# Graph attention layer with layernorm, masked softmax, projected values and residual add

A Trainium2 kernel in raw Bass, and a series of changes to it. Each change is traced through the code, then its result is given.

The kernel handles graphs in groups of four (`GB`): groups 0 and 1 use whole products, later groups use seven half-size products per matrix, and a `Fori` over four unrolled periods runs the steady state from group 3 on. Pool computes layernorm scales, operand sums and low parts; the Scalar engine makes high parts, copies and exponentials; Vector does statistics, masks, softmax reductions, low parts and the residual add; the PE does every matmul into PSUM banks. The sync engine loads `x` and `adj`, transposes the high and low parts into `hT_hi` and `hT_lo`, and stores the output from `x_sb`. The buffers of the high and low parts of h and its sums have two slots by group parity, `x_sb` has four. All ordering is by hand: instructions increment counting semaphores, and consumers wait for counts computed from the group number.

## The inputs

The reference program's inputs, by name, type and shape:

~~~text
x: float32 [64, 128, 512]
adj: int32 [64, 128, 128]
L0_gnn_weight: float32 [512, 512]
L0_gnn_wq: float32 [512, 512]
L0_gnn_wk: float32 [512, 512]
~~~

## The kernel

This version passes the check below. Parts that the changes do not touch are left out, as marked.

~~~python
import concourse.bass as bass
from concourse import mybir
from contextlib import ExitStack
def graph_attention_kernel(nc, x, adj, weight, wq, wk, out):
    F32, F16, BF16, I32 = mybir.dt.float32, mybir.dt.float16, mybir.dt.bfloat16, mybir.dt.int32
    ALU = mybir.AluOpType
    ACT = mybir.ActivationFunctionType
    AX = mybir.AxisListType
    B, N, D = x.shape
    K = D // N
    GB = 4
    G = B // GB
    HG, HD, HK = GB // 2, D // 2, K // 2
    UNROLL = 4
    LAST = G - 1
    FIRST = 2
    LOOPED = FIRST + 1
    TURNS = (LAST - 2 - LOOPED) // UNROLL
    REST = range(LOOPED + TURNS * UNROLL, LAST)
    SCALE_STEPS = 12
    KEY_SCALED, QUERY_SCALED, M_SCALED, W_SCALED = 3, 6, 7, 11
    W_SHIFT = 12
    WARM = 6
    PARTS = (2, 3)
    EPS = 1e-5
    H_SCALE = 2.0 ** 10
    W_TOP = 2.0 ** 13
    T_SCALE = 2.0 ** 15 / (H_SCALE * D * W_TOP)
    P_SCALE = 2.0 ** 14
    EXP_MASK = 0x7F800000
    INV_BITS = float(0x7F000000)
    assert N == 128 and D == 512 and B % GB == 0 and TURNS > 1 and len(REST) >= 2 and LAST % 2
    def later(g):
        return not (isinstance(g, int) and g == 0)
# ... lines 35 to 37 left out
    OPERANDS = {N_P1: ((0, 0), (0, 0)), N_P2: ((0, 1), (1, 0)), N_P3: (S4, (1, 1)), N_P4: ((1, 1), T4),
                N_P5: (S1, T1), N_P6: (S2, T2), N_P7: (S3, T3)}
    def made(g, n):
        return 7 * g + (n - 7 * FIRST)
# ... lines 42 to 45 left out
    def done(g, n):
        return 2 * g + (n - 2 * FIRST)
    def sums(g, n):
        return 4 * g + (n - 4 * FIRST)
    def whole(g, n):
        return 4 * g + n
# ... lines 52 to 55 left out
    with ctx:
        def sb(name, shape, dt):
            return ctx.enter_context(nc.sbuf_tensor(name, shape, dt))
        def pb(name, shape, dt):
            return ctx.enter_context(nc.psum_tensor(name, shape, dt))
        def sem(name):
            return ctx.enter_context(nc.semaphore(name))
# ... lines 63 to 121 left out
        W, QUERY, KEY = range(3)
        w_scale, key_scale, query_scale = (scale_of[:, i:i + 1] for i in (W, KEY, QUERY))
        m_factor = W_TOP / (4 * D)
        M_BACK = m_factor / 2.0 ** (2 * W_SHIFT)
# ... lines 126 to 137 left out
        TA, TB, TE, VA, VB, VE, FREE = range(7)
        M_BANK = [bank[k][:] for k in range(K)]
        def t_bank(g):
            return [bank[k][:] for k in (TB, TE, FREE, TA)] if g == 1 else M_BANK
        def v_bank(g):
            return [bank[k][:] for k in ((TB, TE, TA, FREE) if g == 1 else (VB, VE, FREE, TA))]
        def out_bank(g):
            if isinstance(g, int) and g == 0:
                return [bank[VB][:], bank[VE][:], bank[VA][:], s_flat]
            if isinstance(g, int) and g == LAST:
                return [bank[TB][:], bank[TE][:], bank[TA][:], bank[FREE][:]]
            return [bank[FREE][:], s_flat, bank[TA][:], bank[FREE][:]]
# ... lines 150 to 220 left out
        mask_made = sem("mask_made")
        maskT_landed = [sem(f"maskT_landed{s}") for s in range(2)]
        scores_filled = sem("scores_filled")
        max_found = sem("max_found")
        shift_made = sem("shift_made")
        scores_read = sem("scores_read")
        exp_made = sem("exp_made")
        sum_scaled = sem("sum_scaled")
        inv_made = sem("inv_made")
        p_hi_made = sem("p_hi_made")
        p_split = sem("p_split")
        def turn(i, j):
            return i * (UNROLL // 2) + (j + 1) // 2
        def sum_turn(i, j):
            return i * (UNROLL // 2) + j // 2
        block = ctx.enter_context(nc.Block())
        @block.sync
        def _(sp):
            def load_x(g):
                sp.dma_start(x_sb[:, g % UNROLL], x_dram[:, g * GB:(g + 1) * GB, :]).then_inc(x_loaded[g % UNROLL], 16)
            def load_adj(g):
                sp.dma_start(adj_sb[:, g % 2], adj_dram[:, g * GB:(g + 1) * GB, :]).then_inc(adj_loaded[g % 2], 16)
            def transpose_mask(g):
                s = g % 2
                sp.wait_ge(mask_made, g + 1)
                if g >= 2:
                    sp.wait_ge(scores_read, g - 1)
                sp.dma_start_transpose(maskT[:, s], mask[:, s].rearrange("p b m -> p (b m)")).then_inc(maskT_landed[s], 16)
# ... lines 249 to 255 left out
            def transpose_part(dst, src, s, f, landed):
                sp.dma_start_transpose(dst[:, s, f:f + GB].rearrange("p b k n -> p (b k) n"),
                                       src[:, s, f:f + GB].rearrange("p b d -> p (b d)")).then_inc(landed[s], 16)
            def transpose_h(g):
                if g >= 2:
                    sp.wait_ge(scores_filled, g - 1)
                sp.wait_ge(h_hi_made, GB * (g + 1))
                transpose_part(hT_hi, hn_hi, g % 2, 0, hT_landed)
                sp.wait_ge(h_split, GB * (g + 1))
                transpose_part(hT_lo, hn_lo, g % 2, 0, hT_landed)
            def transpose_sums(g):
                sp.wait_ge(s_hi_made, sums(g, 4))
                transpose_part(hT_hi, hn_hi, g % 2, GB, sT_landed)
                sp.wait_ge(s_split, sums(g, 4))
                transpose_part(hT_lo, hn_lo, g % 2, GB, sT_landed)
            def store(g):
                for b in range(GB):
                    sp.wait_ge(out_read, GB * g + b + 1)
                    sp.dma_start(out_dram[:, g * GB + b:g * GB + b + 1, :],
                                 x_sb[:, g % UNROLL, b:b + 1]).then_inc(stored[g % UNROLL], 16)
            def period(g):
                if g + 1 < G:
                    transpose_h(g + 1)
                    transpose_sums(g + 1)
                store(g - 1)
                if g + 3 < G:
                    sp.wait_ge(stored[(g - 1) % UNROLL], 16 * GB * ((g - 1) // UNROLL + 1))
                    load_x(g + 3)
                if g + 1 < G:
                    transpose_mask(g + 1)
                if g + 3 < G:
                    load_adj(g + 3)
            for r in (0, 2):
                sp.dma_start(wk_sb[:, r], wk[r * N:(r + 1) * N, :]).then_inc(wk_loaded[r], 16)
            for r in range(K):
                sp.dma_start(wq_sb[:, r], wq[r * N:(r + 1) * N, :]).then_inc(wq_loaded[r], 16)
            for b in (0, HG):
                sp.dma_start(x_sb[:, 0, b:b + HG], x_dram[:, b:b + HG, :]).then_inc(x0_loaded[b // HG], 16)
# ... lines 294 to 323 left out
        def _(pool):
# ... lines 325 to 346 left out
            def layernorm_scales(g):
                pool.wait_ge(meanvar_made, GB * g + GB)
                pool.wait_ge(h_made, GB * g)
                nc.gpsimd.tensor_tensor(var_eps[:], mean_var[:, :, 1], eps[:], ALU.add).then_inc(ln_step, 1)
                nc.gpsimd.tensor_tensor(neg_mean[:], mean_var[:, :, 0], minus_one[:], ALU.mult).then_inc(ln_step, 1)
                pool.wait_ge(ln_step, 4 * g + 10)
                nc.gpsimd.tensor_tensor(inv_std[:], var_eps[:], minus_half[:], ALU.pow).then_inc(ln_step, 1)
                pool.wait_ge(ln_step, 4 * g + 11)
                nc.gpsimd.tensor_tensor(rstd[:], inv_std[:], h_scale[:], ALU.mult).then_inc(ln_step, 1)
                pool.wait_ge(ln_step, 4 * g + 12)
                nc.gpsimd.tensor_tensor(shift[:], neg_mean[:], rstd[:], ALU.mult).then_inc(rstd_made, 1)
            def lo_of_h(g, s, b):
                pool.wait_ge(h_hi_made, GB * g + b + 1)
                nc.gpsimd.tensor_tensor(hn_lo[:, s, b], h[:, b], hn_hi[:, s, b], ALU.subtract).then_inc(h_split, 1)
            def quadrant(p, q):
                return h[:, HG * p:HG * (p + 1), HD * q:HD * (q + 1)]
# ... lines 363 to 365 left out
            def sum_s3(g):
                nc.gpsimd.tensor_tensor(s32[:, S3], quadrant(0, 0), quadrant(1, 0), ALU.subtract).then_inc(s_made, 1)
            def sum_s2(g):
                pool.wait_ge(s_made, sums(g, 1))
                nc.gpsimd.tensor_tensor(s32[:, S2], s32[:, S1], quadrant(0, 0), ALU.subtract).then_inc(s_made, 1)
            def sum_s4(g):
                pool.wait_ge(s_made, sums(g, 3))
                nc.gpsimd.tensor_tensor(s32[:, S4], quadrant(0, 1), s32[:, S2], ALU.subtract).then_inc(s_made, 1)
            def lo_of_sum(g, s, n, f):
                pool.wait_ge(s_hi_made, sums(g, n + 1))
                low = hn_lo[:, s, GB + f].rearrange("p (b d) -> p b d", b=HG)
                high = hn_hi[:, s, GB + f].rearrange("p (b d) -> p b d", b=HG)
                nc.gpsimd.tensor_tensor(low, s32[:, f], high, ALU.subtract).then_inc(s_split, 1)
            def sums_of_h(g, s):
                lo_of_h(g, s, 0)
                lo_of_h(g, s, 1)
                sum_s1(g)
                sum_s3(g)
                lo_of_h(g, s, 2)
                lo_of_h(g, s, 3)
                sum_s2(g)
                sum_s4(g)
            def lows_of_sums(g, s, scales=None):
                for n, f in enumerate((S1, S3, S2, S4)):
                    if n == 3 and scales is not None:
                        layernorm_scales(scales)
                    lo_of_sum(g, s, n, f)
            def period(g, j):
                layernorm_scales(g + 2)
                sums_of_h(g + 2, j % 2)
                lows_of_sums(g + 2, j % 2)
            pool.wait_ge(consts_made, 5)
            def lo_of_wk(k):
                pool.wait_ge(wk_scaled_made, k + 1)
                pool.wait_ge(wk_hi_made, k + 1)
                nc.gpsimd.tensor_tensor(wk_lo[:, k], wk_scaled[:, k], wk_hi[:, k], ALU.subtract).then_inc(wk_lo_pool, 1)
            lo_of_wk(0)
            lo_of_wk(1)
# ... lines 404 to 408 left out
            pool.wait_ge(w_split, K)
            nc.gpsimd.tensor_tensor(wt32[:, T1], w_sb[:, 0:HK, HD:], w_sb[:, 0:HK, :HD], ALU.subtract).then_inc(wt_summed, 1)
            nc.gpsimd.tensor_tensor(wt32[:, T3], w_sb[:, HK:, HD:], w_sb[:, 0:HK, HD:], ALU.subtract).then_inc(wt_summed, 1)
            first_scales(1, 0)
            pool.wait_ge(wt_summed, 1)
            nc.gpsimd.tensor_tensor(wt32[:, T2], w_sb[:, HK:, HD:], wt32[:, T1], ALU.subtract).then_inc(wt_summed, 1)
            pool.wait_ge(wt_summed, 3)
            nc.gpsimd.tensor_tensor(wt32[:, T4], w_sb[:, HK:, :HD], wt32[:, T2], ALU.subtract).then_inc(wt_summed, 1)
            first_scales(1, 1)
            for b in range(GB):
                lo_of_h(1, 1, b)
            layernorm_scales(2)
            pool.wait_ge(m_copied, K)
            nc.gpsimd.tensor_tensor(mt32[:, T1], m32[:, 0:HK, HD:], m32[:, 0:HK, :HD], ALU.subtract).then_inc(mt_summed, 1)
            nc.gpsimd.tensor_tensor(mt32[:, T3], m32[:, HK:, HD:], m32[:, 0:HK, HD:], ALU.subtract).then_inc(mt_summed, 1)
            pool.wait_ge(mt_summed, 1)
            nc.gpsimd.tensor_tensor(mt32[:, T2], m32[:, HK:, HD:], mt32[:, T1], ALU.subtract).then_inc(mt_summed, 1)
            pool.wait_ge(mt_summed, 3)
            nc.gpsimd.tensor_tensor(mt32[:, T4], m32[:, HK:, :HD], mt32[:, T2], ALU.subtract).then_inc(mt_summed, 1)
            lo_of_h(2, 0, 0)
            lo_of_h(2, 0, 1)
            sum_s1(2)
            sum_s3(2)
            lo_of_h(2, 0, 2)
            lo_of_h(2, 0, 3)
            sum_s2(2)
            sum_s4(2)
            lows_of_sums(2, 0, scales=3)
            sums_of_h(3, 1)
            lows_of_sums(3, 1, scales=FIRST + 2)
            sums_of_h(FIRST + 2, FIRST % 2)
            lows_of_sums(FIRST + 2, FIRST % 2)
            with pool.Fori(0, TURNS) as i:
                for j in range(LOOPED, LOOPED + UNROLL):
                    period(i * UNROLL + j, j)
            for g in REST:
                if g + 2 < G:
                    period(g, g)
            pool.wait_ge(inv_made, G)
            nc.gpsimd.tensor_tensor(last_p32, exps[:], row_inv[:].unsqueeze(2).to_broadcast([N, GB, N]),
                                    ALU.mult).then_inc(last_p, 1)
            pool.wait_ge(out_filled, GB * LAST)
            pool.wait_ge(last_p, 1)
            for c in (slice(0, 2), slice(2, 3), slice(3, 4)):
                pool.wait_ge(p_hi_made, GB * LAST + c.stop)
                nc.gpsimd.tensor_tensor(p_lo[:, c], last_p32[:, c], p_hi[:, c],
                                        ALU.subtract).then_inc(p_split, c.stop - c.start)
            for f in range(2):
                pool.wait_ge(out_scaled, f + 1)
# ... lines 458 to 460 left out
        def _(act):
            for r in (1, 3):
                act.dma_start(wk_sb[:, r], wk[r * N:(r + 1) * N, :]).then_inc(wk_loaded[r], 16)
            def normalise_h(g, s, b):
                act.wait_ge(rstd_made, 2 * g + 1 + b // HG if isinstance(g, int) and g < 2 else g + 3)
                if isinstance(g, int) and g <= FIRST:
                    if g > 0:
# ... lines 468 to 479 left out
            def hi_of_sum(g, s, n, f):
                act.wait_ge(s_made, sums(g, n + 1))
                nc.scalar.activation(hn_hi[:, s, GB + f].rearrange("p (b d) -> p b d", b=HG), s32[:, f],
                                     ACT.Copy).then_inc(s_hi_made, 1)
            def t_quadrant(p, q):
                return tT_hi[:, HK * q:HK * (q + 1), HG * p:HG * (p + 1), :]
            def v_quadrant(p, q):
                return v_hi[:, HG * p:HG * (p + 1), HD * q:HD * (q + 1)]
# ... lines 488 to 497 left out
            def copy_p5_t(g):
                act.wait_ge(t_filled, made(g, N_P5))
                nc.scalar.activation(p5_t, bank[TE][:], ACT.Copy).then_inc(t_copied, 1)
            def copy_p1_v(g):
                act.wait_ge(v_filled, made_v(g, N_P1))
                act.wait_ge(v_split, 4 * g)
                nc.scalar.activation(bank[VB][:], bank[VA][:], ACT.Copy).then_inc(v_copied, 1)
            def copy_p5_v(g):
                act.wait_ge(v_filled, made_v(g, N_P5))
                nc.scalar.activation(p5_v, bank[VE][:], ACT.Copy).then_inc(v_copied, 1)
            def hi_of_t11(g):
                act.wait_ge(scores_filled, g)
                act.wait_ge(t_filled, made(g, N_P2))
                nc.scalar.activation(t_quadrant(0, 0), t_view(bank[TA][:]), ACT.Copy, scale=T_SCALE).then_inc(t_hi, 1)
# ... lines 512 to 517 left out
            def hi_of_t21(g):
                act.wait_ge(t_filled, made(g, N_P4))
                nc.scalar.activation(t_quadrant(1, 0), t_view(bank[TB][:]), ACT.Copy, scale=T_SCALE).then_inc(t_hi, 1)
            def hi_of_v11(g):
                act.wait_ge(out_filled, GB * g)
                act.wait_ge(v_filled, made_v(g, N_P2))
                nc.scalar.activation(v_quadrant(0, 0), v_view(bank[VA][:]), ACT.Copy, scale=T_SCALE).then_inc(v_hi_made, 1)
            def hi_of_v22(g):
                act.wait_ge(v_summed, done(g, 2))
                nc.scalar.activation(v_quadrant(1, 1), v_view(c22_v), ACT.Copy, scale=T_SCALE).then_inc(v_hi_made, 1)
            def hi_of_v12(g):
                act.wait_ge(v_filled, made_v(g, N_P3))
                nc.scalar.activation(v_quadrant(0, 1), v_view(bank[VE][:]), ACT.Copy, scale=T_SCALE).then_inc(v_hi_made, 1)
            def hi_of_v21(g):
                act.wait_ge(v_filled, made_v(g, N_P4))
                nc.scalar.activation(v_quadrant(1, 0), v_view(bank[VB][:]), ACT.Copy, scale=T_SCALE).then_inc(v_hi_made, 1)
            def exponentials(g):
                act.wait_ge(shift_made, g + 1)
                if later(g):
                    act.wait_ge(p_split, GB * g)
                    act.wait_ge(sum_scaled, g)
                for b in range(GB):
                    nc.scalar.activation(exps[:, b], alpha[:, b], ACT.Exp, bias=shift_max[:, b:b + 1], scale=s_unscale[:],
                                         accum_out=row_sum[:, b:b + 1]).then_inc(exp_made, 1)
            def hi_of_whole_v(g, b):
                act.wait_ge(whole_v, whole(g, b + 1))
                if later(g):
                    act.wait_ge(out_filled, GB * g)
                nc.scalar.activation(v_hi[:, b], v_bank(g)[b], ACT.Copy, scale=T_SCALE).then_inc(v_hi_made, 1)
            def hi_of_whole_t(g, c):
                act.wait_ge(whole_t, whole(g, c + 1))
                if later(g):
                    act.wait_ge(scores_filled, g)
                nc.scalar.activation(tT_hi[:, c], t_bank(g)[c].rearrange("p (b n) -> p b n", b=GB), ACT.Copy,
                                     scale=T_SCALE).then_inc(t_hi, 1)
            def hi_of_p(g, graphs=range(GB)):
                act.wait_ge(inv_made, g + 1)
                if later(g):
                    act.wait_ge(out_filled, GB * g)
                for b in graphs:
                    nc.scalar.activation(p_hi[:, b], exps[:, b], ACT.Copy, scale=row_inv[:, b:b + 1]).then_inc(p_hi_made, 1)
            def period(i, j, nxt2=True):
                g = i * UNROLL + j
                s2 = (j + 2) % UNROLL
                def hi_of_h2(b):
                    hi_of_h(g + 2, j % 2, b, turn(i, j), sum_turn(i, j))
                copy_p1_t(g)
                if isinstance(g, int) and g == FIRST:
                    hi_of_sum(3, 1, 0, S1)
                    exponentials(g - 1)
                    copy_p5_t(g)
                    hi_of_p(g - 1)
                    copy_p1_v(g)
                    hi_of_sum(3, 1, 1, S3)
                    hi_of_t11(g)
                    copy_p5_v(g)
                    hi_of_sum(3, 1, 2, S2)
                    hi_of_sum(3, 1, 3, S4)
                else:
                    exponentials(g - 1)
                    copy_p5_t(g)
                    copy_p1_v(g)
                    copy_p5_v(g)
                    hi_of_p(g - 1)
                    hi_of_t11(g)
                if nxt2:
                    normalise_h(g + 2, s2, 0)
                    normalise_h(g + 2, s2, 1)
                    hi_of_h2(0)
                    normalise_h(g + 2, s2, 2)
                hi_of_v11(g)
                if nxt2:
                    hi_of_h2(1)
                    normalise_h(g + 2, s2, 3)
                    hi_of_h2(2)
                hi_of_t22(g)
                hi_of_t12(g)
                if nxt2:
                    hi_of_h2(3)
                    hi_of_sum(g + 2, j % 2, 0, S1)
                    hi_of_sum(g + 2, j % 2, 1, S3)
                hi_of_t21(g)
                hi_of_v22(g)
                hi_of_v12(g)
                if nxt2:
                    hi_of_sum(g + 2, j % 2, 2, S2)
                hi_of_v21(g)
                if nxt2:
                    hi_of_sum(g + 2, j % 2, 3, S4)
# ... lines 607 to 713 left out
            copy_p1_v(LAST)
            hi_of_p(LAST - 1)
            hi_of_t11(LAST)
            copy_p5_v(LAST)
            hi_of_t22(LAST)
            hi_of_t12(LAST)
            hi_of_t21(LAST)
            exponentials(LAST)
            hi_of_v11(LAST)
            hi_of_p(LAST, range(HG + 1))
            hi_of_v12(LAST)
            hi_of_v22(LAST)
            hi_of_p(LAST, range(HG + 1, GB))
            hi_of_v21(LAST)
            act.wait_ge(s_split, sums(LAST, 4))
            act.wait_ge(out_filled, GB * LAST + 2)
            for f in range(2):
                cols = slice(HD * f, HD * (f + 1))
                nc.scalar.activation(last_out[:, cols], out_bank(LAST)[1][:, cols], ACT.Copy,
                                     scale=out_unscale[:]).then_inc(out_scaled, 1)
            act.wait_ge(out_read, B - 1)
            act.dma_start(out_dram[:, B - 1, :HD], x_sb[:, LAST % UNROLL, GB - 1, :HD]).then_inc(stored[LAST % UNROLL], 16)
        @block.vector
        def _(vec):
            def stats(g, s, loads, b):
                if b == 0:
                    vec.wait_ge(x_loaded[s], 16 * (loads - (s == 0)))
                    if later(g):
                        vec.wait_ge(rstd_made, 2 if isinstance(g, int) and g == 1 else g + 2)
                nc.vector.bn_stats(raw_stats[:, b], x_sb[:, s, b]).then_inc(stats_taken, 1)
            def mean_variance(g, b):
                nc.vector.bn_aggr(mean_var[:, b], raw_stats[:, b]).then_inc(meanvar_made, 1)
            def t_quadrant(dst, p, q):
                return dst[:, HK * q:HK * (q + 1), HG * p:HG * (p + 1), :]
            def v_quadrant(dst, p, q):
                return dst[:, HG * p:HG * (p + 1), HD * q:HD * (q + 1)]
            def lo_of_t(g, n, src, p, q):
                vec.wait_ge(t_hi, 4 * g + n + 1)
                nc.vector.scalar_tensor_tensor(t_quadrant(tT_lo, p, q), src.rearrange("p (c b n) -> p c b n", c=HK, b=HG),
                                               T_SCALE, t_quadrant(tT_hi, p, q), ALU.mult, ALU.subtract).then_inc(t_split, 1)
            def lo_of_v(g, n, src, p, q):
                vec.wait_ge(v_hi_made, 4 * g + n + 1)
                nc.vector.scalar_tensor_tensor(v_quadrant(v_lo, p, q), src.rearrange("p (b d) -> p b d", b=HG),
                                               T_SCALE, v_quadrant(v_hi, p, q), ALU.mult, ALU.subtract).then_inc(v_split, 1)
            def sum_x_t(g):
                vec.wait_ge(t_filled, made(g, N_P6))
                vec.wait_ge(t_copied, done(g, 2))
                nc.vector.tensor_tensor(bank[TE][:], bank[TB][:], p5_t, ALU.add).then_inc(t_summed, 1)
            def sum_c22_t(g):
                vec.wait_ge(t_filled, made(g, N_P7))
                nc.vector.tensor_tensor(c22_t, bank[TB][:], p5_t, ALU.add).then_inc(t_summed, 1)
            def sum_x_v(g):
                vec.wait_ge(v_filled, made_v(g, N_P6))
                vec.wait_ge(v_copied, done(g, 2))
                nc.vector.tensor_tensor(bank[VE][:], bank[VB][:], p5_v, ALU.add).then_inc(v_summed, 1)
            def sum_c22_v(g):
                vec.wait_ge(v_filled, made_v(g, N_P7))
                nc.vector.tensor_tensor(c22_v, bank[VB][:], p5_v, ALU.add).then_inc(v_summed, 1)
            def make_mask(g, s, loads):
                vec.wait_ge(adj_loaded[s], 16 * loads)
                if not isinstance(g, int) or g > 1:
                    vec.wait_ge(maskT_landed[s], 16 * (loads - 1))
                nc.vector.tensor_scalar(mask[:, s], adj_sb[:, s], 0.0, None, ALU.not_equal).then_inc(mask_made, 1)
            def softmax_shift(g, s, loads):
                vec.wait_ge(scores_filled, g + 1)
                vec.wait_ge(maskT_landed[s], 16 * loads)
                if later(g):
                    vec.wait_ge(exp_made, GB * g)
                nc.vector.scalar_tensor_tensor(alpha[:], s_bank[:], 0.0, maskT[:, s], ALU.max,
                                               ALU.mult).then_inc(scores_read, 1)
                vec.wait_ge(scores_read, g + 1)
                nc.vector.tensor_reduce(row_max[:], alpha[:], AX.X, ALU.max).then_inc(max_found, 1)
                vec.wait_ge(max_found, g + 1)
                nc.vector.tensor_scalar(shift_max[:], row_max[:], s_unscale[:], -1.0, ALU.mult,
                                        ALU.mult).then_inc(shift_made, 1)
            def softmax_sum(g):
                vec.wait_ge(exp_made, GB * g + GB)
                nc.vector.tensor_scalar(row_sum_s[:], row_sum[:], 1.0 / P_SCALE, None,
                                        ALU.mult).then_inc(sum_scaled, 1)
                vec.wait_ge(sum_scaled, g + 1)
                if later(g):
                    vec.wait_ge(p_hi_made, GB * g)
                nc.vector.reciprocal(row_inv[:], row_sum_s[:]).then_inc(inv_made, 1)
            def lo_of_p(g):
                for b in range(GB):
                    vec.wait_ge(p_hi_made, GB * g + b + 1)
                    nc.vector.scalar_tensor_tensor(p_lo[:, b], exps[:, b], row_inv[:, b:b + 1], p_hi[:, b], ALU.mult,
                                                   ALU.subtract).then_inc(p_split, 1)
            def residual(g, s, b):
                vec.wait_ge(out_filled, GB * g + b + 1)
                nc.vector.scalar_tensor_tensor(x_sb[:, s, b], out_bank(g)[b], out_unscale[:], x_sb[:, s, b],
                                               ALU.mult, ALU.add).then_inc(out_read, 1)
            def lo_of_whole_v(g, b):
                vec.wait_ge(v_hi_made, GB * g + b + 1)
                nc.vector.scalar_tensor_tensor(v_lo[:, b], v_bank(g)[b], T_SCALE, v_hi[:, b], ALU.mult,
                                               ALU.subtract).then_inc(v_split, 1)
            def lo_of_whole_t(g, c):
                vec.wait_ge(t_hi, K * g + c + 1)
                nc.vector.scalar_tensor_tensor(tT_lo[:, c], t_bank(g)[c].rearrange("p (b n) -> p b n", b=GB), T_SCALE,
                                               tT_hi[:, c], ALU.mult, ALU.subtract).then_inc(t_split, 1)
            def lo_of_mt(f):
                vec.wait_ge(mt_hi_made, f + 1)
                nc.vector.tensor_tensor(mt_lo[:, f], mt32[:, f], mt_hi[:, f], ALU.subtract).then_inc(mt_split, 1)
            def period(i, j, nxt=True, nxt2=True):
                g = i * UNROLL + j
                def stats2(b):
                    stats(g + 2, (j + 2) % UNROLL, i + (j + 2) // UNROLL + 1, b)
                if isinstance(g, int) and g == FIRST:
                    softmax_shift(1, 1, 1)
                    lo_of_whole_v(1, 3)
                    lo_of_mt(2)
                    softmax_sum(1)
                    lo_of_mt(3)
                    lo_of_p(1)
                    stats2(0)
                    stats2(1)
                    lo_of_t(g, 0, bank[TA][:], 0, 0)
                    sum_x_t(g)
                    stats2(2)
                    stats2(3)
                    vec.wait_ge(stats_taken, GB * (g + 2) + GB)
                    for b in range(GB):
                        mean_variance(g + 2, b)
                    residual(1, 1, 0)
                    sum_x_v(g)
                else:
                    softmax_shift(g - 1, (j + 1) % 2, i * (UNROLL // 2) + (j + 1) // 2)
                    if nxt2:
                        stats2(0)
                        stats2(1)
                    softmax_sum(g - 1)
                    if nxt2:
                        stats2(2)
                        stats2(3)
                        vec.wait_ge(stats_taken, GB * (g + 2) + GB)
                    if nxt:
                        make_mask(g + 1, (j + 1) % 2, i * (UNROLL // 2) + (j + 1) // 2 + 1)
                    if nxt2:
                        for b in range(GB):
                            mean_variance(g + 2, b)
                    lo_of_p(g - 1)
                    lo_of_t(g, 0, bank[TA][:], 0, 0)
                    sum_x_t(g)
                    sum_x_v(g)
                    residual(g - 1, (j - 1) % UNROLL, 0)
                for b in range(1, GB):
                    residual(g - 1, (j - 1) % UNROLL, b)
                if isinstance(g, int) and g == FIRST:
                    make_mask(3, 1, 2)
                sum_c22_t(g)
                lo_of_v(g, 0, bank[VA][:], 0, 0)
                sum_c22_v(g)
                lo_of_t(g, 1, c22_t, 1, 1)
                lo_of_t(g, 2, bank[TE][:], 0, 1)
                lo_of_t(g, 3, bank[TB][:], 1, 0)
                lo_of_v(g, 1, c22_v, 1, 1)
                lo_of_v(g, 2, bank[VE][:], 0, 1)
                lo_of_v(g, 3, bank[VB][:], 1, 0)
            def stats_first(b):
                if b % HG == 0:
                    vec.wait_ge(x0_loaded[b // HG], 16)
                nc.vector.bn_stats(raw_stats[:, b], x_sb[:, 0, b]).then_inc(stats_taken, 1)
                vec.wait_ge(stats_taken, b + 1)
                mean_variance(0, b)
# ... lines 878 to 881 left out
            def lo_of_wt(f):
                vec.wait_ge(wt_hi_made, f + 1)
                nc.vector.scalar_tensor_tensor(wt_lo[:, f], wt32[:, f], w_scale, wt_hi[:, f], ALU.mult,
                                               ALU.subtract).then_inc(wt_split, 1)
            def weight_max(w, dst):
                nc.vector.tensor_reduce(dst, w, AX.X, ALU.max, apply_absolute_value=True).then_inc(w_maxed, 1)
            nc.vector.memset(alpha[:, 0:2], 0.0).then_inc(alpha_zeroed, 1)
            def top(i):
# ... lines 890 to 950 left out
            for k in range(K):
                vec.wait_ge(w_hi_made, k + 1)
                nc.vector.scalar_tensor_tensor(w_lo[:, k], w_sb[:, k], w_scale, w_hi[:, k], ALU.mult,
                                               ALU.subtract).then_inc(w_split, 1)
            nc.vector.tensor_scalar(out_unscale[:], pow2[:, W:W + 1], 1.0 / (P_SCALE * H_SCALE * T_SCALE * 2.0 ** W_SHIFT), None,
                                    ALU.mult).then_inc(scale_step, 1)
            stats_all(1, 1, 0)
            stats_all(1, 1, 1)
            for k in range(K):
                vec.wait_ge(m_hi_made, k + 1)
                nc.vector.scalar_tensor_tensor(m_lo[:, k], M_BANK[k], m_scale[:] if k not in PARTS else M_BACK, m_hi[:, k], ALU.mult,
                                               ALU.subtract).then_inc(m_split, 1)
            stats_all(1, 1, 2)
            stats_all(1, 1, 3)
# ... lines 965 to 973 left out
            lo_of_whole_t(0, 2)
            lo_of_whole_t(0, 3)
            lo_of_wt(0)
            lo_of_wt(1)
            lo_of_whole_v(0, 3)
            vec.wait_ge(scale_step, SCALE_STEPS)
            softmax_shift(0, 0, 1)
            lo_of_wt(2)
            softmax_sum(0)
            lo_of_p(0)
            lo_of_whole_t(1, 0)
            lo_of_whole_t(1, 1)
            stats_all(3, 3, 0)
            stats_all(3, 3, 1)
            lo_of_whole_t(1, 2)
            stats_all(3, 3, 2)
            stats_all(3, 3, 3)
            lo_of_whole_t(1, 3)
            for b in range(GB):
# ... lines 993 to 999 left out
            lo_of_whole_v(1, 2)
            period(0, FIRST)
            with vec.Fori(0, TURNS) as i:
                for j in range(LOOPED, LOOPED + UNROLL):
                    period(i + j // UNROLL, j % UNROLL)
            for g in REST:
                period(g // UNROLL, g % UNROLL, nxt=g + 1 < G, nxt2=g + 2 < G)
            softmax_shift(LAST - 1, (LAST - 1) % 2, (LAST - 1) // 2 + 1)
            softmax_sum(LAST - 1)
            lo_of_p(LAST - 1)
            sum_x_t(LAST)
            lo_of_t(LAST, 0, bank[TA][:], 0, 0)
            sum_c22_t(LAST)
            lo_of_t(LAST, 1, c22_t, 1, 1)
            lo_of_t(LAST, 2, bank[TE][:], 0, 1)
            for b in range(HG):
                residual(LAST - 1, (LAST - 1) % UNROLL, b)
            lo_of_t(LAST, 3, bank[TB][:], 1, 0)
            for b in range(HG, GB):
# ... lines 1019 to 1024 left out
            for r in range(HG):
                vec.wait_ge(v_hi_made, 4 * LAST + 2)
                nc.vector.scalar_tensor_tensor(v_lo[:, r, HD:], bank[VE][:, r * HD:(r + 1) * HD], T_SCALE,
                                               v_hi[:, r, HD:], ALU.mult, ALU.subtract).then_inc(v_split, 1)
            lo_of_v(LAST, 2, c22_v, 1, 1)
            for r in range(HG):
                vec.wait_ge(v_hi_made, 4 * LAST + 4)
                nc.vector.scalar_tensor_tensor(v_lo[:, HG + r, :HD], bank[VB][:, r * HD:(r + 1) * HD], T_SCALE,
                                               v_hi[:, HG + r, :HD], ALU.mult, ALU.subtract).then_inc(v_split, 1)
            for b in (0, 2):
                residual(LAST, LAST % UNROLL, b)
            for f in range(2):
                vec.wait_ge(out_filled, B + f)
                o = x_sb[:, LAST % UNROLL, GB - 1, HD * f:HD * (f + 1)]
                nc.vector.scalar_tensor_tensor(o, last_half[f], out_unscale[:], o,
                                               ALU.mult, ALU.add).then_inc(out_read, 1)
        @block.tensor
        def _(pe):
# ... lines 1043 to 1050 left out
            def product_t(s, n, dst, first):
                a, b = OPERANDS[n]
                ah, al = left(hT_hi, s, a), left(hT_lo, s, a)
                bh, bl = right(m_hi, mt_hi, b), right(m_lo, mt_lo, b)
                for c in range(HK):
                    o = dst[:, c * HD:(c + 1) * HD].rearrange("p (b n) -> p b n", b=HG)
                    cols = slice(c * N, (c + 1) * N)
                    for k in range(HK):
                        nc.tensor.matmul(o, bh[:, k, cols], ah[:, :, k], start=first and c == 0 and k == 0, stop=False,
                                         skip_group_check=True)
                        nc.tensor.matmul(o, bh[:, k, cols], al[:, :, k], start=False, stop=False, skip_group_check=True)
                        last = nc.tensor.matmul(o, bl[:, k, cols], ah[:, :, k], start=False, stop=k == HK - 1,
                                                skip_group_check=True)
                last.then_inc(t_filled, 1)
            def product_v(s, n, dst, first):
                a, b = OPERANDS[n]
                ah, al = left(hT_hi, s, a), left(hT_lo, s, a)
                bh, bl = right(w_hi, wt_hi, b), right(w_lo, wt_lo, b)
                for r in range(HG):
                    o = dst[:, r * HD:(r + 1) * HD]
                    for k in range(HK):
                        nc.tensor.matmul(o, ah[:, r, k], bh[:, k], start=first and r == 0 and k == 0, stop=False,
                                         skip_group_check=True)
                        nc.tensor.matmul(o, ah[:, r, k], bl[:, k], start=False, stop=False, skip_group_check=True)
                        last = nc.tensor.matmul(o, al[:, r, k], bh[:, k], start=False, stop=k == HK - 1,
                                                skip_group_check=True)
                last.then_inc(v_filled, 1)
# ... lines 1078 to 1087 left out
            def product_out(g, b):
                dst = out_bank(g)[b]
                nc.tensor.matmul(dst, p_hi[:, b], v_hi[:, b], start=True, stop=False)
                nc.tensor.matmul(dst, p_hi[:, b], v_lo[:, b], start=False, stop=False)
                nc.tensor.matmul(dst, p_lo[:, b], v_hi[:, b], start=False, stop=True).then_inc(out_filled, 1)
            def outs(g):
                pe.wait_ge(p_split, GB * g + 1)
                product_out(g, 0)
                pe.wait_ge(p_split, GB * g + 2)
                pe.wait_ge(scores_read, g + 1)
                product_out(g, 1)
                pe.wait_ge(p_split, GB * g + 3)
                pe.wait_ge(t_split, 4 * g + 5)
                product_out(g, 2)
                pe.wait_ge(p_split, GB * g + 4)
                pe.wait_ge(out_read, GB * g + 1)
                product_out(g, 3)
            def first_use(g, split, f):
                if g == FIRST:
                    pe.wait_ge(split, f + 1)
            def period(i, j):
                g = i * UNROLL + j
                s = j % 2
                pe.wait_ge(hT_landed[s], 2 * 16 * turn(i, j))
                if g == FIRST:
                    pe.wait_ge(v_split, GB + HG + 1)
                product_t(s, N_P1, bank[TA][:], True)
                pe.wait_ge(sT_landed[s], 2 * 16 * sum_turn(i, j))
                if g == FIRST:
                    pe.wait_ge(v_split, GB + HG)
                first_use(g, mt_split, T1)
                product_t(s, N_P5, bank[TE][:], True)
                pe.wait_ge(v_split, 4 * g)
                product_v(s, N_P1, bank[VA][:], True)
                first_use(g, wt_split, T1)
                product_v(s, N_P5, bank[VE][:], True)
                pe.wait_ge(t_copied, done(g, 1))
                product_t(s, N_P2, bank[TA][:], False)
                first_use(g, mt_split, T2)
                product_t(s, N_P6, bank[TB][:], False)
                pe.wait_ge(v_copied, done(g, 1))
                product_v(s, N_P2, bank[VA][:], False)
                first_use(g, wt_split, T2)
                product_v(s, N_P6, bank[VB][:], False)
                outs(g - 1)
                pe.wait_ge(t_summed, done(g, 1))
                first_use(g, mt_split, T3)
                product_t(s, N_P7, bank[TB][:], False)
                pe.wait_ge(v_summed, done(g, 1))
                first_use(g, wt_split, T3)
                product_v(s, N_P7, bank[VB][:], False)
                product_t(s, N_P3, bank[TE][:], False)
                pe.wait_ge(t_summed, done(g, 2))
                first_use(g, mt_split, T4)
                product_t(s, N_P4, bank[TB][:], False)
                product_v(s, N_P3, bank[VE][:], False)
                pe.wait_ge(v_summed, done(g, 2))
                first_use(g, wt_split, T4)
                product_v(s, N_P4, bank[VB][:], False)
                pe.wait_ge(out_read, GB * g - 2)
                scores(g, s)
# ... lines 1149 to 1174 left out
            def spread_row(i, n):
                pe.wait_ge(top_step, 2 * n + 2)
                pe.wait_ge(consts_made, 5)
                nc.tensor.matmul(top_bank[:, N:N + 1], ones[:], top_col[:, i:i + 1], start=True, stop=True).then_inc(top_filled, 1)
            def scaled_m(c, left, right, k, start=False, stop=False):
                mm = nc.tensor.matmul(M_BANK[c], left[:, c - 2, k], right[:, k], start=start, stop=stop)
                if stop:
                    mm.then_inc(m_filled, 1)
# ... lines 1183 to 1221 left out
            for c in PARTS:
                pe.wait_ge(wq_hi_made, c - PARTS[0] + 1)
                for k in range(K):
                    scaled_m(c, wq_hi, wk_hi, k, start=k == 0)
            spread_top(W, 2)
            pe.wait_ge(wk_lo_pool, 3)
            for c in PARTS:
                for k in range(3):
                    scaled_m(c, wq_hi, wk_lo, k)
            spread_row(W, 2)
            for c in PARTS:
                pe.wait_ge(wq_lo_made, c - PARTS[0] + 1)
                for k in range(K):
                    scaled_m(c, wq_lo, wk_hi, k)
            pe.wait_ge(wk_lo_vec, 1)
            for c in PARTS:
                scaled_m(c, wq_hi, wk_lo, 3, stop=True)
            pe.wait_ge(hT0_hi_landed[0], 16)
            for k in range(K):
# ... lines 1241 to 1326 left out
_INS = ["x", "adj", "L0_gnn_weight", "L0_gnn_wq", "L0_gnn_wk"]
def kernel(**inputs):
# ... lines 1329 to 1334 left out
    for name in _INS:
        a = _np.ascontiguousarray(inputs[name])
        arrays[f"in_{name}"] = a
        args.append(nc.dram_tensor(f"in_{name}", a.shape, _mybir.dt.from_np(a.dtype), kind="ExternalInput").ap())
    shape = inputs["x"].shape
    args.append(nc.dram_tensor("out_h", shape, _mybir.dt.float32, kind="ExternalOutput").ap())
# ... lines 1341 to 1344 left out
~~~

## The check

Each version is built for the chip and then run in the instruction-level simulator with its race detector on. The run must end, and the outputs must be finite and agree with the reference within bounds. A version can fail by a data race (a PSUM bank conflict among them), a semaphore race, a deadlock, NaN or inf, wrong values, a read of memory that it has not written, or a refusal by the build. The simulator fills memory that was never written with NaN and refuses most reads of bytes that still belong to an earlier tile.

## Change 1, to the kernel above

~~~diff
--- before.py
+++ after.py
@@ -385,9 +385,9 @@
                 lo_of_h(g, s, 3)
                 sum_s2(g)
                 sum_s4(g)
-            def lows_of_sums(g, s, scales=None):
+            def lows_of_sums(g, s, scales=None, scales_at=None):
                 for n, f in enumerate((S1, S3, S2, S4)):
-                    if n == 3 and scales is not None:
+                    if n == scales_at:
                         layernorm_scales(scales)
                     lo_of_sum(g, s, n, f)
             def period(g, j):
@@ -859,7 +859,9 @@
                 for b in range(1, GB):
                     residual(g - 1, (j - 1) % UNROLL, b)
                 if isinstance(g, int) and g == FIRST:
+                    lo_of_mt(3)
                     make_mask(3, 1, 2)
+                    vec.wait_ge(mt_split, 4)
                 sum_c22_t(g)
                 lo_of_v(g, 0, bank[VA][:], 0, 0)
                 sum_c22_v(g)
~~~

The change makes lows_of_sums place layernorm_scales by a new argument scales_at, and adds lo_of_mt(3) and a wait on mt_split after the residuals of Vector's FIRST period. Two things are to be checked: whether every write of mt_lo[:, 3] is ordered against the PE's reads, and whether layernorm_scales still runs for every group whose rstd_made count other engines wait for.

Each `lo_of_mt` call adds 1 to `mt_split`, and `first_use` waits for `f + 1`, so index 3 stands for count 4. Vector's FIRST period now calls `lo_of_mt(3)` twice, and the earlier call supplies 4. Neither `first_use` nor the added `vec.wait_ge(mt_split, 4)` stands for the second write. That second write is not met first: the added call lies behind `stats2(0)`, which is `stats` for group 4 and waits for `rstd_made` at `g + 2` = 6.

`lows_of_sums(2, 0, scales=3)` and `lows_of_sums(3, 1, scales=FIRST + 2)` pass no `scales_at`, so `n == scales_at` compares 0 to 3 with `None`. `layernorm_scales(3)` and `layernorm_scales(4)` are never issued. `normalise_h` waits for counts 1 to 4 in groups 0 and 1, then for `g + 3`: 5 for group 2, which `layernorm_scales(2)` supplies, and 6 for group 3.

Pool goes on to `lo_of_h(3, 1, 0)`, which waits for `h_hi_made` at 13, group 3's first high part. The Scalar engine makes it only after `normalise_h` of group 3, parked at 6. Pool's next `layernorm_scales` is in `period`, behind that `lo_of_h`. Each waits for the other.

Verdict: it deadlocks.

Result: the version deadlocked.

~~~text
DeadlockException: Deadlock detected!
simulate(): machine quiescent with 42 timeline(s) still parked — deadlock:
  core 0 I-1131: parked on SemWait { wait: SyncWait { sync_type: semaphore, id: 172, ant_name: Some("rstd_made"), wait_mode: sem_ge_imm, wait_value: Some(6), wait_reg: None }, receive_overhead_ns: 4 }
  core 0 I-115: parked on SemWait { wait: SyncWait { sync_type: semaphore, id: 174, ant_name: Some("h_hi_made"), wait_mode: sem_ge_imm, wait_value: Some(16), wait_reg: None }, receive_overhead_ns: 0 }
  core 0 I-2257: parked on SemWait { wait: SyncWait { sync_type: semaphore, id: 161, ant_name: Some("v_hi_made"), wait_mode: sem_ge_imm, wait_value: Some(7), wait_reg: None }, receive_overhead_ns: 7 }
[cut]
~~~

## Change 2, to the kernel above

This one passes the check and is taken as given; a later change starts from it.

~~~diff
--- before.py
+++ after.py
@@ -263,9 +263,10 @@
                 transpose_part(hT_hi, hn_hi, g % 2, 0, hT_landed)
                 sp.wait_ge(h_split, GB * (g + 1))
                 transpose_part(hT_lo, hn_lo, g % 2, 0, hT_landed)
-            def transpose_sums(g):
+            def transpose_sums_hi(g):
                 sp.wait_ge(s_hi_made, sums(g, 4))
                 transpose_part(hT_hi, hn_hi, g % 2, GB, sT_landed)
+            def transpose_sums_lo(g):
                 sp.wait_ge(s_split, sums(g, 4))
                 transpose_part(hT_lo, hn_lo, g % 2, GB, sT_landed)
             def store(g):
@@ -276,11 +277,15 @@
             def period(g):
                 if g + 1 < G:
                     transpose_h(g + 1)
-                    transpose_sums(g + 1)
+                    transpose_sums_hi(g + 1)
+                    if g > 1:
+                        transpose_sums_lo(g + 1)
                 store(g - 1)
                 if g + 3 < G:
                     sp.wait_ge(stored[(g - 1) % UNROLL], 16 * GB * ((g - 1) // UNROLL + 1))
                     load_x(g + 3)
+                if g == 1:
+                    transpose_sums_lo(2)
                 if g + 1 < G:
                     transpose_mask(g + 1)
                 if g + 3 < G:
@@ -385,9 +390,9 @@
                 lo_of_h(g, s, 3)
                 sum_s2(g)
                 sum_s4(g)
-            def lows_of_sums(g, s, scales=None):
+            def lows_of_sums(g, s, scales=None, scales_at=None):
                 for n, f in enumerate((S1, S3, S2, S4)):
-                    if n == 3 and scales is not None:
+                    if n == scales_at:
                         layernorm_scales(scales)
                     lo_of_sum(g, s, n, f)
             def period(g, j):
@@ -433,9 +438,10 @@
             lo_of_h(2, 0, 3)
             sum_s2(2)
             sum_s4(2)
-            lows_of_sums(2, 0, scales=3)
+            lows_of_sums(2, 0, scales=3, scales_at=3)
             sums_of_h(3, 1)
-            lows_of_sums(3, 1, scales=FIRST + 2)
+            lows_of_sums(3, 1, scales=FIRST + 2, scales_at=1)
+            pool.wait_ge(s_split, sums(3, 4))
             sums_of_h(FIRST + 2, FIRST % 2)
             lows_of_sums(FIRST + 2, FIRST % 2)
             with pool.Fori(0, TURNS) as i:
@@ -566,9 +572,9 @@
                     hi_of_sum(3, 1, 0, S1)
                     exponentials(g - 1)
                     copy_p5_t(g)
-                    hi_of_p(g - 1)
                     copy_p1_v(g)
                     hi_of_sum(3, 1, 1, S3)
+                    hi_of_p(g - 1)
                     hi_of_t11(g)
                     copy_p5_v(g)
                     hi_of_sum(3, 1, 2, S2)
@@ -819,21 +825,20 @@
                 def stats2(b):
                     stats(g + 2, (j + 2) % UNROLL, i + (j + 2) // UNROLL + 1, b)
                 if isinstance(g, int) and g == FIRST:
+                    lo_of_whole_v(1, 3)
                     softmax_shift(1, 1, 1)
-                    lo_of_whole_v(1, 3)
-                    lo_of_mt(2)
-                    softmax_sum(1)
-                    lo_of_mt(3)
-                    lo_of_p(1)
                     stats2(0)
                     stats2(1)
-                    lo_of_t(g, 0, bank[TA][:], 0, 0)
-                    sum_x_t(g)
+                    softmax_sum(1)
                     stats2(2)
                     stats2(3)
                     vec.wait_ge(stats_taken, GB * (g + 2) + GB)
                     for b in range(GB):
                         mean_variance(g + 2, b)
+                    lo_of_p(1)
+                    lo_of_mt(2)
+                    lo_of_t(g, 0, bank[TA][:], 0, 0)
+                    sum_x_t(g)
                     residual(1, 1, 0)
                     sum_x_v(g)
                 else:
@@ -859,7 +864,9 @@
                 for b in range(1, GB):
                     residual(g - 1, (j - 1) % UNROLL, b)
                 if isinstance(g, int) and g == FIRST:
+                    lo_of_mt(3)
                     make_mask(3, 1, 2)
+                    vec.wait_ge(mt_split, 4)
                 sum_c22_t(g)
                 lo_of_v(g, 0, bank[VA][:], 0, 0)
                 sum_c22_v(g)
@@ -1117,7 +1124,8 @@
                     pe.wait_ge(v_split, GB + HG)
                 first_use(g, mt_split, T1)
                 product_t(s, N_P5, bank[TE][:], True)
-                pe.wait_ge(v_split, 4 * g)
+                if g > FIRST:
+                    pe.wait_ge(v_split, 4 * g)
                 product_v(s, N_P1, bank[VA][:], True)
                 first_use(g, wt_split, T1)
                 product_v(s, N_P5, bank[VE][:], True)
@@ -1129,6 +1137,8 @@
                 product_v(s, N_P2, bank[VA][:], False)
                 first_use(g, wt_split, T2)
                 product_v(s, N_P6, bank[VB][:], False)
+                if g == FIRST:
+                    pe.wait_ge(v_split, 4 * g)
                 outs(g - 1)
                 pe.wait_ge(t_summed, done(g, 1))
                 first_use(g, mt_split, T3)
~~~

## Change 3, on top of change 2

~~~diff
--- before.py
+++ after.py
@@ -1124,8 +1124,7 @@
                     pe.wait_ge(v_split, GB + HG)
                 first_use(g, mt_split, T1)
                 product_t(s, N_P5, bank[TE][:], True)
-                if g > FIRST:
-                    pe.wait_ge(v_split, 4 * g)
+                pe.wait_ge(v_split, 4 * g)
                 product_v(s, N_P1, bank[VA][:], True)
                 first_use(g, wt_split, T1)
                 product_v(s, N_P5, bank[VE][:], True)
@@ -1137,8 +1136,6 @@
                 product_v(s, N_P2, bank[VA][:], False)
                 first_use(g, wt_split, T2)
                 product_v(s, N_P6, bank[VB][:], False)
-                if g == FIRST:
-                    pe.wait_ge(v_split, 4 * g)
                 outs(g - 1)
                 pe.wait_ge(t_summed, done(g, 1))
                 first_use(g, mt_split, T3)
~~~

The change makes the PE wait for v_split to reach 4 * g before the first product_v in every period, FIRST included, and drops the separate FIRST wait before outs(g - 1). Two things are to be checked: whether lo_of_whole_v(1, 3) can finish without PE work that follows the wait, and whether outs(1) still finds v_lo complete and bank[FREE] released.

At FIRST, `4 * g` is 8, and count 8 of `v_split` comes from `lo_of_whole_v(1, 3)`, the first call in Vector's FIRST period. It waits only for `v_hi_made` at 8, made by `hi_of_whole_v(1, 3)`, which needs `whole_v` at 8 and `out_filled` at 4. The PE's FIRST period adds to `out_filled` only through `outs(1)`, counts 5 to 8, and its `product_v` calls add to `v_filled`, not `whole_v`. The Scalar engine's FIRST period begins its `v_hi_made` counts at 9 with `hi_of_v11`. So count 8 needs no product that follows the PE's wait.

`outs(1)` stands later in the PE's own order than the wait for 8, and counts 5 to 8 are group 1's four `v_lo` writes, so `v_lo` is complete. It stays so: `lo_of_v(2, 0, ...)` waits for `v_hi_made` at 9, and `hi_of_v11(2)` first waits for `out_filled` at 8.

`out_bank(1)[0]` is `bank[FREE]`, also `v_bank(1)[3]`. Its Scalar reader is covered by `v_hi_made` 8 and its Vector reader by `v_split` 8. `product_out(1, 3)` reuses the bank only after `out_read` reaches 5, group 1's first residual.

Verdict: it passes the check.

Result: the version passed the check.

## Change 4, to the kernel above

~~~diff
--- before.py
+++ after.py
@@ -227,6 +227,7 @@
         exp_made = sem("exp_made")
         sum_scaled = sem("sum_scaled")
         inv_made = sem("inv_made")
+        p_made = sem("p_made")
         p_hi_made = sem("p_hi_made")
         p_split = sem("p_split")
         def turn(i, j):
@@ -263,9 +264,10 @@
                 transpose_part(hT_hi, hn_hi, g % 2, 0, hT_landed)
                 sp.wait_ge(h_split, GB * (g + 1))
                 transpose_part(hT_lo, hn_lo, g % 2, 0, hT_landed)
-            def transpose_sums(g):
+            def transpose_sums_hi(g):
                 sp.wait_ge(s_hi_made, sums(g, 4))
                 transpose_part(hT_hi, hn_hi, g % 2, GB, sT_landed)
+            def transpose_sums_lo(g):
                 sp.wait_ge(s_split, sums(g, 4))
                 transpose_part(hT_lo, hn_lo, g % 2, GB, sT_landed)
             def store(g):
@@ -276,8 +278,12 @@
             def period(g):
                 if g + 1 < G:
                     transpose_h(g + 1)
-                    transpose_sums(g + 1)
+                    transpose_sums_hi(g + 1)
+                    if g > 1:
+                        transpose_sums_lo(g + 1)
                 store(g - 1)
+                if g == 1:
+                    transpose_sums_lo(2)
                 if g + 3 < G:
                     sp.wait_ge(stored[(g - 1) % UNROLL], 16 * GB * ((g - 1) // UNROLL + 1))
                     load_x(g + 3)
~~~

The change declares a semaphore p_made and splits transpose_sums in two, issuing group 2's low half after store(0) and before load_x(4). Two things are to be checked: whether store(0) can be issued without any work that needs sT_landed[0] to count that low half, and whether hn_lo[:, 0, GB:] keeps group 2's sums until transpose_sums_lo(2) has read them.

`store(0)` waits for `out_read` at 1 to 4, and the residuals behind those counts wait for `out_filled` at 1 to 4. The PE's FIRST period issues `outs(1)`, counts 5 to 8 of `out_filled`, and Vector's FIRST period issues `residual(1, 1, b)`, counts 5 to 8 of `out_read`. Group 0's counts precede both periods. The PE asks `sT_landed[0]` for 32 only after `pe.wait_ge(v_split, GB + HG + 1)`, count 7, made by `lo_of_whole_v(1, 2)`, the Vector call just ahead of `period(0, FIRST)`. So `store(0)` needs nothing behind that wait, and the low half follows once `s_split` reaches `sums(2, 4)` = 4.

Slot 0 of the sums in `hn_lo` is next written by `lo_of_sum` for group 4, which waits for `s_hi_made` at 9 or more. Count 9 is `hi_of_sum` of group 4 in the Scalar engine's FIRST period, behind `copy_p5_t(g)`. That copy waits for `N_P5`, which the PE issues after 32, two full counts of 16. The Trainium skill's DMA page says the full 16 means all data landed, so the low transpose has finished reading. No instruction uses `p_made`.

Verdict: it passes the check.

Result: the version passed the check.
